# A change to a kernel

A Trainium2 kernel in raw Bass. Each change is traced through the code before it is run; then its result is given, and at the end why.

## The inputs

From the reference program:

~~~python
kernel_name = 'mk_prb_d2_jaxref_r8_f4cc2d'
~~~

The reference program's inputs, by name, type and shape:

~~~text
L0_attn_hidden_states: float32 [1, 1024, 512]
L0_attn_q_a_w: float32 [512, 192]
L0_attn_q_a_norm_w: float32 [192]
L0_attn_q_b_w: float32 [192, 6144]
L0_attn_kv_a_w: float32 [512, 128]
L0_attn_kv_a_norm_w: float32 [64]
L0_attn_kv_b_w: float32 [64, 8192]
L0_attn_o_w: float32 [4096, 512]
L0_attn_idx_wq_w: float32 [512, 2048]
L0_attn_idx_wk_w: float32 [512, 128]
L0_attn_idx_weights_w: float32 [512, 16]
L0_ffn_w1: float32 [1376, 512]
L0_ffn_w3: float32 [1376, 512]
L0_ffn_w2: float32 [512, 1376]
L0_ffn_lora_A1: float32 [16, 512]
L0_ffn_lora_B1: float32 [1376, 16]
L0_ffn_lora_A3: float32 [16, 512]
L0_ffn_lora_B3: float32 [1376, 16]
L0_ffn_lora_A2: float32 [16, 1376]
L0_ffn_lora_B2: float32 [512, 16]
L1_attn_Wq: float32 [512, 512]
L1_attn_Wkv: float32 [512, 256]
L1_attn_Wo: float32 [512, 512]
L1_attn_bo: float32 [512]
L1_ffn_inter_w: float32 [512, 2048]
L1_ffn_inter_b: float32 [2048]
L1_ffn_output_w: float32 [2048, 512]
L1_ffn_output_b: float32 [512]
~~~

## The kernel

This version passes the check below. Parts that the changes do not touch are left out, as marked.

~~~python
from contextlib import ExitStack
import numpy as np
import concourse.bass as bass
from concourse import mybir
F32 = mybir.dt.float32
F32R = mybir.dt.float32r
BF16 = mybir.dt.bfloat16
ALU = mybir.AluOpType
ACT = mybir.ActivationFunctionType
AX_X = mybir.AxisListType.X
P = 128
S = 1024
D = 512
ST = S // P
DT = D // P
HALF = 512
PAIR = 2 * P
EPS = 1e-5
H = 32
NOPE, ROPE, VD = 128, 64, 128
QKD = NOPE + ROPE
QR, KVR = 192, 64
QLOAD = ((0, 0, 0, P), (1, 0, P, QR), (1, QR - P, P, QR))
IH, ID, TOPK = 16, 128, 128
# ... lines 25 to 32 left out
START = 1
TAKEN = -3.0e38
MASK_OFF = [P * t * (t + 1) // 2 for t in range(ST + 1)]
def f32(ap):
    return ap.bitcast(F32)
class Ctx:
# ... lines 39 to 41 left out
    def sb(self, name, shape, dt=F32):
        return self.stack.enter_context(self.nc.sbuf_tensor(name, shape, dt))
    def sem(self, name):
        if name in Ctx.named:
            return Ctx.named[name]
        s = self.sem_stack.enter_context(self.nc.semaphore(name))
        self.mine.append(s)
        return s
    def sems(self, name, n):
        return [self.sem(f"{name}{i}") for i in range(n)]
    def begin(self):
        old = [s for c in Ctx.finished for s in c.mine]
# ... lines 54 to 71 left out
        for c in Ctx.finished:
            c.sem_stack.close()
        Ctx.finished = []
    def finish(self):
        Ctx.finished.append(self)
def names(prefix, plain, **counted):
    return [prefix + n for n in plain.split()] + [f"{prefix}{n}{i}" for n, k in counted.items() for i in range(k)]
INDEX_AND_NETWORK = names("ix_", "iqh_done iql_done wc_done scored fqkv_in fo_in f_turned fT_done folded rot_done abs_done "
                          "vo_done abs_out vo_out rot_passed", relu_done=2, added=2)
# ... lines 81 to 91 stand in the diff
LAYER1 += names("ga_", "scored max_done turned nt_done sel_done weighed ctx_done", q_in=3, k_in=3, shift_in=3, st_done=2,
                exp_done=2)
LAYER1 += names("t_", "bias_in bias_done x_ready w2h_done w2l_done h_done gh_done gl_done used summed x_done stored",
                w1_in=2, w2_in=4)
def reserve(nc, wanted):
    c = Ctx(nc, None)
    for n in wanted:
        Ctx.named[n] = c.sem(n)
# ... lines 100 to 107 left out
def pause(eng, sem, value, passed):
    eng.wait_ge(sem, START + value)
# ... lines 110 to 118 left out
def opening(nc, ce, later, ix, ps, ident, ident_d, strip, strip_d, x, x_dram, q_b_w, kv_b_w, o_w, wabs_d, wvo_d, idx, xnh, xnl,
            q_a_w, kv_a_w, wk_w, ww_w, qn_w, kvn_w, rope_t, xq, kh, kl, vst, ikh, ikl, aw, sg):
# ... lines 121 to 126 left out
    with ExitStack() as st:
        cf = Ctx(nc, st)
        wq = cf.sb("op_wq", [P, NS, 2, 2 * QKD])
# ... lines 130 to 156 left out
        (ident_in, strip_in, w_in, c_in, stat, var_done, std_done, rstd_done, xn_done, x_turned, xh_done, xl_done, wh_done,
         wl_done, w_turned, wT_done, folded, abs_done, vo_done, pe_copied, latted, lat_done, dve_step, ss_done, rms_done,
         tok_done, turned, hi_done, lo_done, vh_done) = (ce.sem("op_" + n) for n in names)
        x_in = ce.sems("op_x_in", ST)
        raw_in, abs_out, vo_out = (ce.sems("op_" + n, NS) for n in ("raw_in", "abs_out", "vo_out"))
        wo_in = ce.sems("op_wo_in", NO)
# ... lines 163 to 167 left out
        with nc.Block() as block:
            @block.sync
            def _(sp):
# ... lines 171 to 199 left out
                sp.dma_start(strip[:, :], strip_d).then_inc(strip_in, 16)
# ... lines 201 to 454 left out
def index_weights(cx, ce, wq_w):
    return dict(w=cx.sb("ix_w", [P, 2, DT, P]), wh=cx.sb("ix_wh", [P, 2, DT, P], F32R),
                wl=cx.sb("ix_wl", [P, 2, DT, P], F32R), raw_in=ce.sems("ix_raw_in", 2), wh_done=ce.sem("ix_wh_done"),
                wl_done=ce.sem("ix_wl_done"), projected=ce.sem("ix_projected"), w_v=wq_w.rearrange("(k p) (j a n) -> j p a k n", p=P, a=2, n=ID))
def index_queries(pe, ps, ix, xnh, xnl, a, piece):
    h, k = divmod(piece, DT)
    at = slice(max(h * HALF, P), (h + 1) * HALF)
# ... lines 462 to 536 left out
def index_scores(nc, ps, xnh, xnl, ix, ikh, ikl, aw, sg, idx, ident, q_b_w, kv_b_w, o_w, wabs_d, wvo_d,
                 fz):
    with ExitStack() as st:
        c = Ctx(nc, st)
        w, wh, wl, w_v = ix["w"], ix["wh"], ix["wl"], ix["w_v"]
        raw_in, wh_done, wl_done = ix["raw_in"], ix["wh_done"], ix["wl_done"]
# ... lines 543 to 548 left out
        iqh_done, iql_done, wc_done, scored = (
# ... lines 550 to 579 left out
        with nc.Block() as block:
# ... lines 581 to 706 left out
            def _(act):
# ... lines 708 to 724 left out
                def relus(i, a, more, last):
                    act.wait_ge(wc_done, START + i * 2 + a + 1)
                    for t in range(FIRST, ST):
# ... lines 728 to 744 left out
                        act.activation(r[:, u % 2, 0:W], slots[u % 2][:, 0:W], ACT.Relu,
                                       scale=awc[:, a, t:t + 1]).then_inc(relu_done[u % 2], 1)
# ... lines 747 to 785 left out
def lora_ffn(nc, tag, ps, ident, xnh, xnl, x, x_dram, fz, w2, A2, B2, beside, qm, qsems, first_weights, table_d, tables, top_done):
# ... lines 787 to 790 left out
    with ExitStack() as st:
# ... lines 792 to 823 left out
        with nc.Block() as block:
            @block.sync
            def _(sp):
# ... lines 827 to 830 left out
                def first(u):
# ... lines 832 to 942 left out
            def _(act):
# ... lines 944 to 975 left out
                def highs(k):
                    n = size[k]
                    gh, gl, w2h, w2l = late(k)
                    if k == 0:
                        act.wait_ge(wl_done, START + NU)
# ... lines 981 to 1012 left out
                for k in range(1, NC):
                    highs(k)
                    if k == 4:
                        act.wait_ge(qsems["raw_in"], START + 16)
                        act.copy(q_wh, wraw).then_inc(qsems["wh_done"], 1)
# ... lines 1018 to 1020 left out
            def _(pool):
                def low(u):
                    n = size[u // 2]
                    pool.wait_ge(wf_done, START + u + 1)
                    pool.wait_ge(wh_done, START + u + 1)
                    pool.tensor_tensor(split(wl[:, u % 4])[:, :, 0:n], split(wf[:, u % 4])[:, :, 0:n],
                                       split(f32(wh[:, u % 4]))[:, :, 0:n], ALU.subtract).then_inc(wl_done, 1)
# ... lines 1028 to 1053 left out
                pool.wait_ge(wl_done, START + 1)
                low(1)
                pool.wait_ge(wl_done, START + 2)
                low_b(3)
                low_a2(0)
                for u in range(NU):
                    if u + AHEAD < NU:
                        low(u + AHEAD)
                        pool.wait_ge(wl_done, START + u + AHEAD + 1)
# ... lines 1063 to 1075 left out
                for k in range(1, NC):
                    lows(k)
                    if k == 4:
                        pool.wait_ge(qsems["wh_done"], START + 1)
                        pool.tensor_tensor(q_wl, wraw, f32(q_wh), ALU.subtract).then_inc(qsems["wl_done"], 1)
            @block.vector
            def _(dve):
                beside(dve)
                dve.wait_ge(x_in, START + 16 * ST)
                for t in range(ST):
# ... lines 1086 to 1092 stand in the diff
    NT = 3
    CPH = 12
    NBUF = 3
    with ExitStack() as st:
        c = Ctx(nc, st)
        sm = [c.sb(f"{tag}_sm{k}", [P, (S, HALF)[k]]) for k in range(2)]
        p = [c.sb(f"{tag}_p{k}", [P, 2, (S, HALF)[k]]) for k in range(2)]
        nmax = c.sb(tag + "_nmax", [P, 4])
# ... lines 1101 to 1111 stand in the diff
        STEPS = [(0, j) for j in range(4)] + [(1, j) for j in range(8)]
        NSTEP = len(STEPS)
        AT = {14: (0, 1), 15: (2, 3), 16: (4,), 17: (5, 6), 18: (7,), 19: (8,), 20: (9, 10), 21: (11,)}
        sems = dict(scored=scored)
# ... lines 1116 to 1125 left out
        def run(step):
            for u in range(-AHEAD, 0):
                step(0, u, IT)
            for i in range(IT):
                for u in range(NU):
                    step(i, u, IT - 1 - i)
        def there(v, left):
            return v >= 0 and (v < NU or left > 0)
        def place(i, v):
            n = 2 * i + v // ST
            _, t, _, _ = unit(v % NU)
            return n % NBUF, t // 4, slice((t % 4) * P, (t % 4 + 1) * P)
        q = qwork["make"](c, sems)
        c.begin()
        with nc.Block() as block:
            @block.tensor
            def _(pe):
                qh, ql = qwork["bufs"]
                def scores(i, v):
                    a, t, kind, w = unit(v % NU)
                    q["ready"](pe, i, v)
                    if v >= 2 or i > 0:
                        pe.wait_ge(max_done, START + i * NU + v - 1)
                    at = slice(t * P, (t + 1) * P)
                    for j, (l, r) in enumerate(((qh, kh), (qh, kl), (ql, kh))):
# ... lines 1151 to 1154 left out
                    ins.then_inc(scored, 1)
                def turn(i, v):
                    _, t, kind, w = unit(v % NU)
                    pe.wait_ge(norm_done, START + i * NU + v + 1)
                    for n, j0, m in chunks_of(v):
                        if v >= 2 or i > 0:
                            pe.wait_ge(pt_done[n % NT], START + (i * 2 + v // ST) * (CPH // NT) + n // NT)
# ... lines 1162 to 1165 left out
                        ins.then_inc(turned, 1)
                def weigh(i, s):
                    half, j = STEPS[s]
                    off = max(j * P - half * HALF, 0)
                    if j == 0:
                        for n in range(NT):
                            pe.wait_ge(pt_done[n], START + (i * 2 + 2) * (CPH // NT))
                        if i * 2 + half:
                            pe.wait_ge(ctx_done, START + i * 2 + half)
# ... lines 1175 to 1178 left out
                    ins.then_inc(weighed, 1)
# ... lines 1180 to 1192 left out
                for u in range(NU, 22):
                    for s in AT[u]:
                        weigh(IT - 1, s)
            @block.vector
            def _(dve):
                def maximum(i, v):
                    a, t, kind, w = unit(v % NU)
                    dve.wait_ge(scored, START + i * NU + v + 1)
                    dve.tensor_tensor_reduce(out=sm[kind][:, 0:w], in0=slots[kind][:, 0:w],
                                             in1=maskb[:, MASK_OFF[t]:MASK_OFF[t + 1]],
                                             scale=-scale, scalar=3.0e38, op0=ALU.add, op1=ALU.min,
                                             accum_out=nmax[:, v % 4:v % 4 + 1]).then_inc(max_done, 1)
                def inverse(i, v):
                    k = v % 4
                    dve.wait_ge(exp_done, START + i * NU + v + 1)
                    dve.reciprocal(rinv[:, k:k + 1], rsum[:, k:k + 1]).then_inc(inv_done, 1)
                def keep(i, v):
                    buf, g, at = place(i, v)
                    for n, j0, m in chunks_of(v):
                        if n % NT:
                            dve.wait_ge(turned, START + (i * 2 + v // ST) * CPH + n + 1)
                            dve.tensor_copy(pt[g][:, buf, j0:j0 + m, at],
                                            bank4(ps, bank_t[n % NT])[:, 0:m]).then_inc(pt_done[n % NT], 1)
# ... lines 1216 to 1226 left out
            def _(act):
                def exponential(i, v):
                    a, t, kind, w = unit(v % NU)
                    act.wait_ge(max_done, START + i * NU + v + 1)
                    before = i * NU + v - 4
                    if before >= 0:
                        act.wait_ge(turned, START + before // ST * CPH + chunks_of(before % NU)[-1][0] + 1)
                    act.activation(p[kind][:, v // 2 % 2, 0:w], sm[kind][:, 0:w], ACT.Exp,
                                   bias=nmax[:, v % 4:v % 4 + 1], scale=-1.0,
                                   accum_out=rsum[:, v % 4:v % 4 + 1]).then_inc(exp_done, 1)
                def keep(i, v):
                    buf, g, at = place(i, v)
                    for n, j0, m in chunks_of(v):
                        if n % NT == 0:
                            if v % ST == 0 and i * 2 + v // ST >= NBUF:
                                act.wait_ge(weighed, START + ((i * 2 + v // ST - NBUF) // 2 + 1) * NSTEP)
                            act.wait_ge(turned, START + (i * 2 + v // ST) * CPH + n + 1)
                            act.copy(pt[g][:, buf, j0:j0 + m, at], bank4(ps, bank_t[n % NT])[:, 0:m]).then_inc(
                                pt_done[n % NT], 1)
# ... lines 1246 to 1253 stand in the diff
                    if u == 6 and i > 0:
                        take_ctx(i - 1, 1)
                    if there(u + 6, left):
                        exponential(i, u + 6)
# ... lines 1258 to 1262 left out
                take_ctx(IT - 1, 0)
                take_ctx(IT - 1, 1)
            @block.gpsimd
            def _(pool):
                def normalise(i, v):
                    a, t, kind, w = unit(v % NU)
                    pool.wait_ge(inv_done, START + i * NU + v + 1)
                    mine = p[kind][:, v // 2 % 2, 0:w]
                    pool.tensor_scalar(mine, mine, rinv[:, v % 4:v % 4 + 1], 1.0, ALU.mult, ALU.mult).then_inc(
                        norm_done, 1)
# ... lines 1273 to 1279 left out
            def _(sp):
                q["sp_first"](sp)
                for i in range(IT):
                    q["sp"](sp, i, IT - 1 - i)
                    if i == 0:
# ... lines 1285 to 1296 stand in the diff
    pieces = [(2, 0, 0), (4, 0, 1), (7, 1, 0), (10, 1, 1)]
    NPC = len(pieces)
    W_STEP = 12
    FIRST = 0
    bank_q = 7
# ... lines 1302 to 1306 left out
    def make(c, sems):
# ... lines 1308 to 1312 left out
        raw_in, tab_in, wh_done, wl_done = (qsems[n] for n in ("raw_in", "tab_in", "wh_done", "wl_done"))
        q_mm, q_evac, add_done, qh_done, q_lo_done = (
            c.sem("lq_" + n) for n in ("q_mm", "q_evac", "add_done", "qh_done", "q_lo_done"))
        scored = sems["scored"]
# ... lines 1317 to 1320 left out
        def of_step(u, left):
            return [k for k, (s, _, _) in enumerate(pieces) if s == u and left > 0]
        def pe_piece(pe, pair, k):
            _, a, g = pieces[k]
            n = pair * NPC + k
            pe.wait_ge(wl_done, START + pair + 1)
            if pair != FIRST:
                pe.wait_ge(q_evac, START + n)
            at = slice(g * HALF, (g + 1) * HALF)
            parts = ((wh[:, 0, a], xq[:, 0, at]), (wh[:, 0, a], xq[:, 2, at]), (wl[:, 0, a], xq[:, 0, at]),
                     (wh[:, 1, a], xq[:, 1, at]), (wl[:, 1, a], xq[:, 1, at]))
            for h, (left, right) in enumerate(parts):
# ... lines 1333 to 1335 left out
        def dve_piece(dve, pair, k):
# ... lines 1337 to 1341 left out
            at = slice(g * HALF, (g + 1) * HALF)
# ... lines 1343 to 1350 left out
        def act_high(act, pair, k):
            _, a, g = pieces[k]
            act.wait_ge(add_done, START + pair * NPC + k + 1)
            if pair > 0:
                act.wait_ge(scored, START + (pair - 1) * 2 * ST + (a + 1) * ST)
# ... lines 1356 to 1361 left out
        def act_weights(act, pair):
            act.wait_ge(raw_in, START + pair * 16 + 16)
            act.wait_ge(q_mm, START + pair * NPC)
            act.copy(wh, wraw).then_inc(wh_done, 1)
        def pool_weights(pool, pair):
            pool.wait_ge(wh_done, START + pair + 1)
            pool.tensor_tensor(wl, wraw, f32(wh), ALU.subtract).then_inc(wl_done, 1)
# ... lines 1369 to 1422 left out
        def sp_hook(sp, i, left):
            if left > 1:
                sp.wait_ge(wl_done, START + i + 2)
# ... lines 1426 to 1428 left out
        q.update(tables_free=tables_free, ready=ready, pe=pe_hook, dve=dve_hook, act=act_hook, pool=pool_hook, sp=sp_hook, pe_first=pe_first,
                 dve_first=dve_first, act_first=act_first, pool_first=pool_first, sp_first=sp_first)
# ... lines 1431 to 1433 left out
NB1 = 3
KR1 = 3 * HD1
KQ1 = 2 * KR1
UNITS1 = REP1 * ST
def loaded(g):
    return 16 * 6 * (g // NB1 + (2 if g % NB1 == 0 else 1))
def shift_group(sp, qst, nT, first, g):
    b = g % NB1
    sp.wait_ge(first["nt_done"], START + g + 1)
    for h in range(REP1):
        r0 = KQ1 + h % 2
        sp.dma_start(f32(qst[r0:r0 + 1, b, h // 2]).rearrange("o (t n) -> o t n", n=P),
                     nT[h * ST:(h + 1) * ST, g % 2]).then_inc(first["shift_in"][b], 16)
def load_group(sp, qkd, qst, kst, q_in, k_in, g, at=slice(0, S)):
    b = g % NB1
    q_v = qkd[:, 0:D, :].rearrange("l (g h a p) t -> g a l p h t", h=2, a=2, p=HD1)
    k_v = qkd[:, D:, :].rearrange("l (g p) t -> g l p t", p=HD1)
    for a in range(2):
        for r, l in enumerate((0, 0, 1)):
            r0 = KR1 * a + r * HD1
            sp.dma_start(f32(kst[r0:r0 + HD1, b, a, at]), k_v[g][l][:, at]).then_inc(k_in[b], 16)
        for r, l in enumerate((0, 1, 0)):
            r0 = KR1 * a + r * HD1
            sp.dma_start(f32(qst[r0:r0 + HD1, b, :, at]), q_v[g][a][l][:, :, at]).then_inc(q_in[b], 16)
OUT_SLOTS = 4
def load_outputs(sp, ctxn, ctx_d, wvo_d, raw_in, half, k):
    cr, wr = (ctxn[:, m:m + 2].rearrange("p m (h n) -> p (m h) n", h=2) for m in (0, 2))
    s = k % OUT_SLOTS
# ... lines 1462 to 1468 stand in the diff
    NT1 = NQ + 1
    KD = G1 * HD1
    NW = D + 2 * KD
    BLOCKS = [NQ] + list(range(NQ)) + [NQ + 1]
# ... lines 1473 to 1488 left out
    lows = [n for n, task in enumerate(tasks) if task[0] == "T"]
    with ExitStack() as st:
        cf = Ctx(nc, st)
        w = ahead["r"]
        wh_more = cf.sb("oq_wh", [P, 2, DT, P], F32R)
        wh = [t[:, k] for t in (ahead["h"], ahead["l"], wh_more) for k in range(2)]
# ... lines 1495 to 1501 left out
        norm = [raw[:, 0], raw[:, 1], sums[:, 0, 0:HALF], sums[:, 0, HALF:]]
        def four(t, m):
            return t[:, m:m + 2].rearrange("p m (h n) -> p (m h) n", h=2)
        ch, cl, oh_w, ol_w = four(oh, 0), four(oh, 2), four(ol, 0), four(ol, 2)
# ... lines 1506 to 1514 stand in the diff
        wq_v = wq.rearrange("(k p) n -> p k n", p=P)
        wkv_v = wkv.rearrange("(k p) (g e n) -> k e p g n", p=P, e=2, n=HD1)
        steps = [(half, k, k % NS, half * NK // NS + k // NS) for half in range(2) for k in range(NK)]
        c.begin()
        with nc.Block() as block:
            @block.sync
            def _(sp):
                def load_block(n):
                    m = BLOCKS[n]
                    if n >= 2:
                        sp.wait_ge(wl_done, START + n - 1)
# ... lines 1526 to 1528 left out
                        for k in range(DT):
                            sp.dma_start(w[:, n % 2, k].rearrange("p (g n) -> p g n", n=HD1),
                                         wkv_v[k][m - NQ]).then_inc(w_in[n % 2], 16)
                for half, k, s, u in steps:
# ... lines 1533 to 1538 stand in the diff
                for n, i in enumerate(lows):
                    _, m, h = tasks[i]
                    at = slice(h * HALF, (h + 1) * HALF)
                    sp.wait_ge(lo_done, START + n + 1)
                    for l, o in enumerate((oh, ol)):
# ... lines 1544 to 1554 stand in the diff
                    sp.wait_ge(stored[m], START + 64)
            @block.gpsimd
            def _(pool):
                def low_block(n):
                    pool.wait_ge(wh_done, START + n + 1)
                    at = slice(BLOCKS[n] * P, (BLOCKS[n] + 1) * P)
                    pool.tensor_tensor(wl[:, :, at], w[:, n % 2], f32(wh[BLOCKS[n]]), ALU.subtract).then_inc(wl_done, 1)
                for half, k, s, u in steps:
                    pool.wait_ge(split_done[s], START + u + 1)
                    pool.tensor_tensor(ol_w[:, s], wr[:, s], f32(oh_w[:, s]), ALU.subtract).then_inc(wvl_done[s], 1)
                    if (half, k) in SPLIT_AT:
# ... lines 1566 to 1578 stand in the diff
                    act.wait_ge(var_done, START + g + 1)
                    mine = std[:, 4 * g:4 * g + 4]
                    act.activation(mine, mine, ACT.Sqrt).then_inc(std_done, 1)
                def high_x(t):
                    act.wait_ge(turned, START + t + 1)
                    act.copy(xnh[:, :, t * P:(t + 1) * P], bank4(ps, t)).then_inc(xh_done, 1)
                def high_block(n):
                    act.wait_ge(w_in[n % 2], START + LANDED[n])
                    act.copy(wh[BLOCKS[n]], w[:, n % 2]).then_inc(wh_done, 1)
                def high(n):
                    kind, m, h = tasks[n]
                    act.wait_ge(done, START + n + 1)
                    if kind == "T":
                        act.copy(oh[:, m, h * HALF:(h + 1) * HALF], ps[:, n % 4, :]).then_inc(hi_done, 1)
                    else:
                        v = ps[:, n % 4, 0:KD].rearrange("p (g n) -> p g n", n=HD1)
                        act.copy(v32[:, m, :, 0:HD1], v).then_inc(hi_done, 1)
# ... lines 1596 to 1607 left out
                for n in range(len(tasks)):
# ... lines 1609 to 1614 left out
                    if n == LAST + 1:
                        act.wait_ge(first["turned"], START + 1)
                        act.copy(nT[:, 0], ps[0:UNITS1, 7, 0:P]).then_inc(first["nt_done"], 1)
# ... lines 1618 to 1620 left out
            def _(dve):
# ... lines 1622 to 1638 left out
                def normal(t):
                    if t >= 4:
                        dve.wait_ge(turned, START + t - 3)
                    dve.tensor_scalar(norm[t % 4], x[:, t], mv[:, t, 0:1], rstd[:, t:t + 1], ALU.subtract,
                                      ALU.mult).then_inc(xn_done, 1)
                def low_x(t):
                    dve.wait_ge(xh_done, START + t + 1)
                    at = slice(t * P, (t + 1) * P)
                    dve.tensor_tensor(xnl[:, :, at], bank4(ps, t), f32(xnh[:, :, at]), ALU.subtract).then_inc(xl_done, 1)
                def maximum(v):
                    h, t = units[v]
                    wide = (t + 1) * P
                    dve.wait_ge(first["scored"], START + v + 1)
                    if v >= 2:
                        dve.wait_ge(first["max_done"], START + v - 1)
                    dve.tensor_tensor_reduce(out=ctxn[:, v % 2, 0:wide], in0=slots[v % 2][:, 0:wide], in1=strip[:, S - wide:],
                                             scale=-1.0, scalar=3.0e38, op0=ALU.add, op1=ALU.min,
                                             accum_out=nmax[:, 0, h * ST + t:h * ST + t + 1]).then_inc(first["max_done"], 1)
                def low(n):
                    _, m, h = tasks[n]
                    dve.wait_ge(hi_done, START + n + 1)
                    at = slice(h * HALF, (h + 1) * HALF)
                    dve.tensor_tensor(ol[:, m, at], ps[:, n % 4, :], f32(oh[:, m, at]), ALU.subtract).then_inc(lo_done, 1)
# ... lines 1662 to 1672 stand in the diff
                        add(2 * (k - 2))
                        add(2 * (k - 2) + 1)
                    if k == 4:
                        measure(0)
# ... lines 1677 to 1707 left out
            def _(pe):
                def turn(t):
# ... lines 1710 to 1712 left out
                    ins.then_inc(turned, 1)
                def score(v):
                    h, t = units[v]
                    if v in (0, UNITS1 // 2):
                        pe.wait_ge(q_in[0], START + 96 * (v // (UNITS1 // 2) + 1))
                        pe.wait_ge(k_in[0], START + 96 * (v // (UNITS1 // 2) + 1))
                    if v >= 2:
                        pe.wait_ge(first["max_done"], START + v - 1)
                    wide = (t + 1) * P
                    for k0 in range(0, wide, HALF):
                        k1 = min(k0 + HALF, wide)
                        ins = pe.matmul(slots[v % 2][:, k0:k1], qst[0:KQ1, 0, h // 2, t * P:(t + 1) * P],
                                        kst[0:KQ1, 0, h % 2, k0:k1], start=True, stop=True)
                    ins.then_inc(first["scored"], 1)
                def task(n):
                    kind, m, h = tasks[n]
                    if n == 0:
                        pe.wait_ge(wl_done, START + len(BLOCKS))
# ... lines 1731 to 1733 left out
                    if n >= 4:
                        pe.wait_ge(hi_done, START + n - 3)
                        pe.wait_ge(lo_done, START + len([i for i in lows if i <= n - 4]))
                    for k in range(DT):
                        if kind == "T":
# ... lines 1739 to 1741 left out
                            if k == DT - 1:
                                ins.then_inc(done, 1)
                        else:
# ... lines 1745 to 1747 left out
                            if k == DT - 1:
                                ins.then_inc(done, 1)
# ... lines 1750 to 1761 left out
                for n in range(len(tasks)):
# ... lines 1763 to 1766 left out
                    if n == LAST:
                        pe.wait_ge(first["max_done"], START + UNITS1)
                        pe.transpose(ps[0:UNITS1, 7, 0:P], nmax[:, 0], ident[:, :]).then_inc(first["turned"], 1)
# ... lines 1770 to 1776 left out
def spread_scales(sp, g, inv_d, rest):
    csum, sums, inv_out = rest["csum"], rest["sums"], rest["inv_out"]
    sp.wait_ge(rest["inv_done"], START + g + 1)
    for half in range(2):
# ... lines 1781 to 1784 left out
    if g >= 4:
        sp.wait_ge(rest["norm_done"], START + g // 2 - 1)
    for h in range(REP1):
        for half in range(2):
# ... lines 1789 to 1792 left out
def invert_sums(dve, g, rest):
    dve.wait_ge(rest["sum_in"][g % 2], START + 16 * 2 * REP1 * (g // 2 + 1))
    dve.reciprocal(rest["csum"][:, g % 2], rest["csum"][:, g % 2]).then_inc(rest["inv_done"], 1)
def scale_heads(eng, k, ctxn, rest):
    eng.wait_ge(rest["scale_in"][k % 2], START + (k // 2 + 1) * 16 * 4 * REP1)
    eng.wait_ge(rest["ctx_in"][k % 2], START + 64 * (k // 2 + 1))
    eng.tensor_tensor(ctxn[:, k], ctxn[:, k], rest["sums"][:, k % 2], ALU.mult).then_inc(rest["norm_done"], 1)
# ... lines 1800 to 1803 left out
def load_first(sp, ahead, w1, k):
# ... lines 1805 to 1814 left out
def grouped_attention(nc, ps, ident, strip, qkd, raw_d, inv_d, v32, ctxn, qst, kst, q_in, k_in, rest, nmax, nT,
# ... lines 1816 to 1819 left out
    LEAD = 3
    SCALE = HD1 ** -0.5
    KQ = KQ1
    STEPS = [(0, j) for j in range(4)] + [(1, j) for j in range(8)]
    NSTEP = len(STEPS)
    UNITS = UNITS1
# ... lines 1826 to 1835 left out
    with ExitStack() as st:
# ... lines 1837 to 1840 left out
        scored, max_done, turned, nt_done = (first[n] for n in ("scored", "max_done", "turned", "nt_done"))
        shift_in = first["shift_in"]
        sel_done, weighed, ctx_done = (c.sem("ga_" + n) for n in ("sel_done", "weighed", "ctx_done"))
        st_done, exp_done = (c.sems("ga_" + n, 2) for n in ("st_done", "exp_done"))
# ... lines 1845 to 1847 left out
        with nc.Block() as block:
# ... lines 1849 to 1885 left out
            def _(pe):
# ... lines 1887 to 1939 left out
                for g in range(G1):
                    done = lead
                    for s in range(NSTEP):
                        later = g + 1 if s < NSTEP - LEAD else g + 2
                        first = done if s < NSTEP - LEAD else done - UNITS
# ... lines 1945 to 1972 left out
            def _(dve):
                def maximum(g, v):
# ... lines 1975 to 1983 left out
                    dve.tensor_tensor_reduce(out=sm[kind][:, 0:w], in0=slots[kind][:, 0:w], in1=strip[:, S - w:],
                                             scale=-1.0, scalar=3.0e38, op0=ALU.add, op1=ALU.min,
# ... lines 1986 to 1993 left out
            def _(act):
                def exponential(g, s, p):
# ... lines 1996 to 2001 left out
                    act.activation(pt[:, n % RING, 2 * p:2 * p + 2, off:HALF], ps[:, 2 * p:2 * p + 2, 0:q1 - q0], ACT.Exp,
                                   scale=SCALE).then_inc(exp_done[p], 1)
# ... lines 2004 to 2044 left out
def heads_and_ffn(nc, ps, xnh, xnl, x, ctxn, raw_d, inv_d, rest, wo, bo, w1, w2, b2_d, out_d, ahead):
# ... lines 2046 to 2048 left out
    with ExitStack() as st:
# ... lines 2050 to 2077 left out
        with nc.Block() as block:
            @block.sync
            def _(sp):
                def first(k):
# ... lines 2082 to 2209 left out
def top_keys(dve, c_sem, idx, maskb, strip):
# ... lines 2211 to 2220 left out
    dve.tensor_copy(maskb[:, 0:P], strip[:, S - P:]).then_inc(c_sem[0], 1)
    n += 1
    for tiles in ((7, 6), (5, 4), (3, 2), (1,)):
        M = len(tiles)
# ... lines 2225 to 2227 left out
        with dve.Fori(0, ROUNDS // 4) as r:
            for k in range(4):
                done = n + 2 * M * k
                for a, t in enumerate(tiles):
                    if k or a == 0:
                        pause(dve, c_sem[0], r * 8 * M + (done - M + a + 1 if k else n), c_sem[2])
                    dve.max(top8[:, a * 8:a * 8 + 8], row(t)).then_inc(c_sem[0], 1)
                for a, t in enumerate(tiles):
                    pause(dve, c_sem[0], r * 8 * M + (done + a + 1), c_sem[2])
# ... lines 2237 to 2243 left out
def two_layers(nc, ins, consts, out):
    ident_d, strip_d, rope_d, cos_d, sin_d = consts
    scratch = lambda name, shape, dt=F32: nc.dram_tensor(name, shape, dt, kind="Internal").ap()
    wabs_d = scratch("wabs_d", (H // 2, P, 2 * PAIR))
    wvo_d = scratch("wvo_d", (H // 2, P, D))
    ctx0_d = scratch("ctx0_d", (H // 2, P, S))
# ... lines 2250 to 2252 left out
    I = lambda n: ins[n]
    with ExitStack() as top:
        c = Ctx(nc, top)
        ps = top.enter_context(nc.psum_tensor("ps", [P, 8, HALF], F32))
        ident = c.sb("ident", [P, P])
        strip = c.sb("strip", [P, S])
        x = c.sb("x", [P, ST, D])
        idx = c.sb("idx", [P, MASK_OFF[ST]])
        Ctx.named = {}
        first_sems, attention_sems = reserve(nc, INDEX_AND_NETWORK), reserve(nc, ATTENTION0)
        layer1_sems = []
        cj = Ctx(nc, top)
        outs_in = cj.sems("oq_raw_in_", 4)
        Ctx.finished = []
        with ExitStack() as layer0:
            c0 = Ctx(nc, layer0)
            maskb = c0.sb("maskb", [P, MASK_OFF[ST]], BF16)
            kh = c0.sb("kh", [P, S], F32R)
            kl = c0.sb("kl", [P, S], F32R)
            vst = c0.sb("vst", [P, ST, KVR])
            xq = c0.sb("xq", [P, 3, S], F32R)
            qm = query_memory(c0)
            tables = (idx[:, 0:S], idx[:, S:2 * S])
            qsems = {n: c0.sem("lq_" + n) for n in ("raw_in", "tab_in", "wh_done", "wl_done")}
            with ExitStack() as early:
                ce = Ctx(nc, early)
# ... lines 2279 to 2281 left out
                found, top_passed, top_done = ce.sem("top_step"), ce.sem("top_passed"), ce.sem("top_done")
# ... lines 2283 to 2285 left out
                with ExitStack() as index:
                    cx = Ctx(nc, index)
# ... lines 2288 to 2292 left out
                    opening(nc, ce, (first_sems, attention_sems), ix, ps, ident, ident_d, strip, strip_d, x, x0_d, I("L0_attn_q_b_w"), I("L0_attn_kv_b_w"),
                            I("L0_attn_o_w"), wabs_d, wvo_d, idx, xnh, xnl, I("L0_attn_q_a_w"), I("L0_attn_kv_a_w"),
                            I("L0_attn_idx_wk_w"), I("L0_attn_idx_weights_w"), I("L0_attn_q_a_norm_w"),
                            I("L0_attn_kv_a_norm_w"), rope_d, xq, kh, kl, vst, ikh, ikl, aw, sg)
                    index_scores(nc, ps, xnh, xnl, ix, ikh, ikl, aw, sg, idx, ident, I("L0_attn_q_b_w"), I("L0_attn_kv_b_w"),
                                 I("L0_attn_o_w"), wabs_d, wvo_d, fz)
                lora_ffn(nc, "f0", ps, ident, xnh, xnl, x, x0_d, fz, I("L0_ffn_w2"), I("L0_ffn_lora_A2"), I("L0_ffn_lora_B2"),
                         lambda dve: top_keys(dve, (found, top8, top_passed, top_done), idx, maskb, strip), qm, qsems, wabs_d[0],
                         (cos_d, sin_d), tables, top_done)
            qwork = latent_queries(nc, ps, ident, xq, wabs_d, qm, qsems, tables)
            def renew(sp):
                retire(sp, ce)
                retire(sp, first_sems)
# ... lines 2306 to 2312 stand in the diff
            c1 = Ctx(nc, layer1)
            xnh = c1.sb("xnh1", [P, DT, S], F32R)
            xnl = c1.sb("xnl1", [P, DT, S], F32R)
            ca = Ctx(nc, layer1)
            ctxn = idx[:, 0:DT * S].rearrange("p (k n) -> p k n", k=DT)
            rest = dict(raw=ca.sb("raw", [P, 2, HALF]), csum=ca.sb("csum", [P, 2, 2, REP1 * HALF // P]),
                        sums=ca.sb("sums", [P, 2, S]))
            for name in ("inv_done", "norm_done", "inv_out"):
                rest[name] = ca.sem(name)
            for name in ("raw_out", "sum_in", "ctx_in", "scale_in"):
                rest[name] = ca.sems(name, 2)
            ahead = dict(r=ca.sb("ah_r", [P, 2, DT, P]), h=ca.sb("ah_h", [P, 2, DT, P], F32R),
                         l=ca.sb("ah_l", [P, 2, DT, P], F32R), high=ca.sem("ah_high"), low=ca.sem("ah_low"),
                         hidden=ca.sem("ah_hidden"),
                         b1=ca.sb("ah_b1", [P, F1 // P]), b1_in=ca.sem("ah_b1_in"))
            ahead["in"] = ca.sems("ah_in", 2)
            with ExitStack() as inner:
                ci = Ctx(nc, inner)
                v32 = ci.sb("v32", [P, ST, G1, 2 * HD1])
                qst = ci.sb("ga_qst", [P, NB1, 2, S], F32R)
                kst = ci.sb("ga_kst", [P, NB1, 2, S], F32R)
                nmax = ci.sb("ga_nmax", [P, 2, UNITS1])
                nT = idx[0:UNITS1, DT * S:DT * S + 2 * P].rearrange("p (k n) -> p k n", k=2)
                q_in, k_in = ca.sems("ga_q_in", NB1), ca.sems("ga_k_in", NB1)
                first = {n: ca.sem("ga_" + n) for n in ("scored", "max_done", "turned", "nt_done")}
# ... lines 2338 to 2344 stand in the diff
            heads_and_ffn(nc, ps, xnh, xnl, x, ctxn, raw_d, inv_d, rest, I("L1_attn_Wo"), I("L1_attn_bo"),
                          I("L1_ffn_inter_w"), I("L1_ffn_output_w"), I("L1_ffn_output_b"),
                          out.rearrange("b s d -> (b s) d"), ahead)
            ca.finish()
        layer1_sems[1].finish()
        c.finish()
        Ctx(nc, top).begin()
# ... lines 2352 to 2356 left out
def constants():
    ident = np.eye(P, dtype=np.float32)
    strip = np.zeros((P, S), np.float32)
    strip[:, S - P:] = np.where(np.arange(P)[:, None] >= np.arange(P)[None, :], 0.0, MASKED)
# ... lines 2361 to 2366 left out
    return {"c_ident": ident, "c_strip": strip, "c_rope": rope, "c_cosT": cosT, "c_sinT": sinT}
# ... lines 2368 to 2384 left out
~~~

## The check

Each version is built for the chip and then run in the instruction-level simulator with its race detector on. The run must end, and the outputs must be finite and agree with the reference within bounds. A version can fail by a data race, a semaphore race, a deadlock, NaN or inf, wrong values, a read of memory that it has not written, or a refusal by the build. The simulator fills memory that was never written with NaN and refuses most reads of bytes that still belong to an earlier tile.

## Change 1, to the kernel above

~~~diff
--- before.py
+++ after.py
@@ -81,11 +81,11 @@
 INDEX_AND_NETWORK += names("f0_", "zero b2_in b2_turned b2_high b2_low wf_done wh_done wl_done a2_high a2_low folded2 "
                            "w2f_done hidden h_done g_done gh_done gl_done w2h_done w2l_done used summed x_in x_done",
                            w2_in=2)
-ATTENTION0 = names("a0_", "scored max_done exp_done inv_done norm_done turned ctx_done weighed ctx_out", pt_done=3)
+ATTENTION0 = names("a0_", "scored max_done exp_done inv_done norm_done turned ctx_done weighed", pt_done=3, ctx_out=2)
 ATTENTION0 += names("lq_", "raw_in tab_in wh_done wl_done q_mm q_evac add_done qh_done q_lo_done")
 ATTENTION0 += names("oq_", "", raw_in_=4)
 TO_QUERIES = names("oq_", "x_done stat var_done std_done rstd_done xn_done turned xh_done xl_done wh_done wl_done done "
-                   "hi_done lo_done ones_done zero_a zero_b", split_done_=4, cl_done_=4, wvl_done_=4, used_=4, stored=5,
+                   "hi_done lo_done ones_done formed", split_done_=4, cl_done_=4, wvl_done_=4, used_=4, stored=5,
                    w_in=2)
 LAYER1 = names("", "inv_done norm_done inv_out", raw_out=2, sum_in=2, ctx_in=2, scale_in=2)
 LAYER1 += names("ah_", "high low hidden b1_in", **{"in": 2})
@@ -1086,7 +1086,7 @@
                     dve.wait_ge(summed, START + t + 1)
                     dve.tensor_tensor(x[:, t], ps[:, t, :], x[:, t], ALU.add).then_inc(x_done, 1)
         c.finish()
-def latent_attention(nc, tag, ps, maskb, scale, kh, kl, vst, qwork, ctx_d, load_first, renew):
+def latent_attention(nc, tag, ps, maskb, scale, kh, kl, vst, qwork, ctx_d, kept, load_first, renew):
     IT = H // 2
     NU = 2 * ST
     AHEAD = 7
@@ -1101,11 +1101,11 @@
         rsum = c.sb(tag + "_rsum", [P, 4])
         rinv = c.sb(tag + "_rinv", [P, 4])
         pt = [c.sb(f"{tag}_pt{g}", [P, NBUF, 4 * g + 4, HALF]) for g in range(2)]
-        ctxst = c.sb(tag + "_ctxst", [P, S])
+        ctxst = [c.sb(tag + "_ctxst", [P, HALF])[:, :], kept]
         (scored, max_done, exp_done, inv_done, norm_done, turned, ctx_done) = (
             c.sem(f"{tag}_{n}") for n in ("scored", "max_done", "exp_done", "inv_done", "norm_done", "turned", "ctx_done"))
         pt_done = c.sems(tag + "_pt_done", NT)
-        weighed, ctx_out = c.sem(tag + "_weighed"), c.sem(tag + "_ctx_out")
+        weighed, ctx_out = c.sem(tag + "_weighed"), c.sems(tag + "_ctx_out", 2)
         slots = [ps[:, 0:2, :].rearrange("p b n -> p (b n)"), ps[:, 2, :]]
         bank_t = (3, 4, 5)
         bank_c = 6
@@ -1246,8 +1246,8 @@
                 def take_ctx(i, half):
                     act.wait_ge(weighed, START + i * NSTEP + (4, NSTEP)[half])
                     if i > 0:
-                        act.wait_ge(ctx_out, START + i * 16)
-                    act.copy(ctxst[:, half * HALF:(half + 1) * HALF], ps[:, bank_c, :]).then_inc(ctx_done, 1)
+                        act.wait_ge(ctx_out[half], START + i * 16)
+                    act.copy(ctxst[half], ps[:, bank_c, :]).then_inc(ctx_done, 1)
                 def step(i, u, left):
                     if u == 0 and i > 0:
                         take_ctx(i - 1, 0)
@@ -1285,12 +1285,13 @@
                         renew(sp)
                     if i == IT - 1:
                         q["tables_free"](sp)
-                        sp.wait_ge(ctx_out, START + 16 * OUT_SLOTS)
+                        sp.wait_ge(ctx_out[0], START + 16 * OUT_SLOTS)
                         for k in range(OUT_SLOTS):
                             load_first(sp, k)
-                    sp.wait_ge(ctx_done, START + 2 * i + 2)
-                    sp.dma_start(ctx_d[i], ctxst[:, :]).then_inc(ctx_out, 16)
-                sp.wait_ge(ctx_out, START + 16 * IT)
+                    for half in range(2):
+                        sp.wait_ge(ctx_done, START + 2 * i + half + 1)
+                        sp.dma_start(ctx_d[i][:, half * HALF:(half + 1) * HALF], ctxst[half]).then_inc(ctx_out[half], 16)
+                sp.wait_ge(ctx_out[0], START + 16 * IT)
         c.finish()
 def latent_queries(nc, ps, ident, xq, wabs_d, qm, qsems, tables):
     cosT, sinT = tables
@@ -1462,7 +1463,7 @@
     sp.dma_start(cr[:, s], ctx_d[k][:, half * HALF:(half + 1) * HALF]).then_inc(raw_in[s], 16)
     sp.dma_start(wr[:, s], wvo_d[k]).then_inc(raw_in[s], 16)
 def outputs_to_queries(nc, c, ps, ident, x, ctx_d, wvo_d, raw_in, xnh, xnl, wq, wkv, qkd, v32, ctxn, raw, sums, qst, kst, q_in,
-                       k_in, strip, nmax, nT, first, ahead):
+                       k_in, strip, nmax, nT, first, ahead, ctx_out):
     NS = OUT_SLOTS
     NK = H // 2
     NQ = D // P
@@ -1506,9 +1507,9 @@
         cr, wr = four(ctxn, 0), four(ctxn, 2)
         slots = [ps[:, 4 + 2 * k:6 + 2 * k, :].rearrange("p b n -> p (b n)") for k in range(2)]
         names = ("x_done", "stat", "var_done", "std_done", "rstd_done", "xn_done", "turned", "xh_done", "xl_done",
-                 "wh_done", "wl_done", "done", "hi_done", "lo_done", "ones_done", "zero_a", "zero_b")
+                 "wh_done", "wl_done", "done", "hi_done", "lo_done", "ones_done", "formed")
         (x_done, stat, var_done, std_done, rstd_done, xn_done, turned, xh_done, xl_done, wh_done, wl_done, done,
-         hi_done, lo_done, ones_done, zero_a, zero_b) = (c.sem("oq_" + n) for n in names)
+         hi_done, lo_done, ones_done, formed) = (c.sem("oq_" + n) for n in names)
         split_done, cl_done, wvl_done, used = (
             c.sems(f"oq_{n}_", NS) for n in ("split_done", "cl_done", "wvl_done", "used"))
         stored, w_in = c.sems("oq_stored", NT1), c.sems("oq_w_in", 2)
@@ -1533,6 +1534,7 @@
                     if u:
                         sp.wait_ge(cl_done[s], START + u)
                         sp.wait_ge(wvl_done[s], START + u)
+                        sp.wait_ge(ctx_out[half], START + 16 * (k + 1))
                         load_outputs(sp, ctxn, ctx_d, wvo_d, raw_in, half, k)
                     if (half, k) in LOAD_AT:
                         load_block(LOAD_AT[half, k])
@@ -1544,11 +1546,11 @@
                         sp.dma_start(qkd[l][m * P:(m + 1) * P, at], f32(o[:, m, at])).then_inc(stored[m], 16)
                     if m == 0:
                         if h == 0:
-                            sp.wait_ge(zero_a, START + 2)
-                            sp.wait_ge(zero_b, START + 3)
+                            sp.wait_ge(formed, START + 4)
                         sp.wait_ge(stored[NQ], START + 32 * (h + 1))
                         sp.wait_ge(stored[0], START + 32 * (h + 1))
                         load_group(sp, qkd, qst, kst, q_in, k_in, 0, at)
+                sp.wait_ge(formed, START + 8)
                 load_group(sp, qkd, qst, kst, q_in, k_in, 1)
                 shift_group(sp, qst, nT, first, 0)
                 for m in range(1, NQ):
@@ -1566,13 +1568,13 @@
                         low_block(SPLIT_AT[half, k])
                     if (half, k) == (0, 5):
                         pool.memset(v32[:, :, :, HD1:], 1.0).then_inc(ones_done, 1)
-                    if (half, k) == (0, 7):
-                        pool.memset(f32(kst[:, :, 1]), 0.0).then_inc(zero_b, 1)
-                        pool.wait_ge(zero_b, START + 1)
-                        pool.memset(f32(kst[KQ1:KQ1 + 2, :, 1]), 1.0).then_inc(zero_b, 1)
-                        pool.wait_ge(zero_b, START + 2)
-                        pool.memset(f32(kst[KQ1:KQ1 + 1, :, 1]), 0.0).then_inc(zero_b, 1)
-                        pool.wait_ge(zero_b, START + 3)
+                for n, at in enumerate((slice(0, 1), slice(1, NB1))):
+                    pool.memset(f32(kst[:, at, :]), 0.0).then_inc(formed, 1)
+                    pool.wait_ge(formed, START + 4 * n + 1)
+                    pool.memset(f32(kst[KQ1:KQ1 + 1, at, 0]), 1.0).then_inc(formed, 1)
+                    pool.memset(f32(kst[KQ1:KQ1 + 2, at, 1]), 1.0).then_inc(formed, 1)
+                    pool.wait_ge(formed, START + 4 * n + 3)
+                    pool.memset(f32(kst[KQ1:KQ1 + 1, at, 1]), 0.0).then_inc(formed, 1)
             @block.scalar
             def _(act):
                 def root(g):
@@ -1662,11 +1664,6 @@
                 for half, k, s, u in steps:
                     dve.wait_ge(split_done[s], START + u + 1)
                     dve.tensor_tensor(cl[:, s], cr[:, s], f32(ch[:, s]), ALU.subtract).then_inc(cl_done[s], 1)
-                    if (half, k) == (0, 6):
-                        dve.memset(f32(kst[:, :, 0]), 0.0).then_inc(zero_a, 1)
-                    if (half, k) == (0, 8):
-                        dve.wait_ge(zero_a, START + 1)
-                        dve.memset(f32(kst[KQ1:KQ1 + 1, :, 0]), 1.0).then_inc(zero_a, 1)
                     if half == 0:
                         continue
                     if k in (2, 3):
@@ -2306,7 +2303,7 @@
                 for wanted in (TO_QUERIES, LAYER1):
                     layer1_sems.append(reserve(nc, wanted))
                     announce(sp, layer1_sems[-1])
-            latent_attention(nc, "a0", ps, maskb, QKD ** -0.5, kh, kl, vst, qwork, ctx0_d,
+            latent_attention(nc, "a0", ps, maskb, QKD ** -0.5, kh, kl, vst, qwork, ctx0_d, idx[:, DT * S:DT * S + HALF],
                              lambda sp, k: load_outputs(sp, idx[:, 0:DT * S].rearrange("p (k n) -> p k n", k=DT), ctx0_d, wvo_d,
                                                         outs_in, 0, k), renew)
         with ExitStack() as layer1:
@@ -2338,7 +2335,7 @@
                 first["shift_in"] = ca.sems("ga_shift_in", NB1)
                 outputs_to_queries(nc, ca, ps, ident, x, ctx0_d, wvo_d, outs_in, xnh, xnl, I("L1_attn_Wq"), I("L1_attn_Wkv"), qkd,
                                    v32, ctxn, rest["raw"], rest["sums"], qst, kst, q_in, k_in, strip, nmax, nT, first,
-                                   ahead)
+                                   ahead, [Ctx.named[f"a0_ctx_out{h}"] for h in range(2)])
                 grouped_attention(nc, ps, ident, strip, qkd, raw_d, inv_d, v32, ctxn, qst, kst, q_in, k_in, rest, nmax,
                                   nT, first, ahead, xnh, xnl, I("L1_ffn_inter_w"), I("L1_ffn_inter_b"),
                                   (attention_sems, layer1_sems[0]))
~~~

### Trace

1. The hunks, in order.
- Names: `a0_ctx_out` becomes `a0_ctx_out0`, `a0_ctx_out1`; `zero_a`, `zero_b` become `formed`.
- `latent_attention` gains `kept`.
- `ctxst` becomes two [128, 512] buffers: a local tile and `kept`; `ctx_out` becomes two semaphores.
- `take_ctx` waits on `ctx_out[half]` and writes `ctxst[half]` from PSUM bank 6.
- SP stores each half separately to `ctx_d[i]`; the final wait is on `ctx_out[0]` only.
- `outputs_to_queries` gains `ctx_out` and `formed`.
- SP waits on `ctx_out[half]` before `load_outputs` when `u` is nonzero.
- SP waits `formed >= START + 4` before group 0 and `START + 8` before group 1.
- The Pool memsets of `kst` move behind the loop, split by buffer (0, then 1 to 2).
- The VectorE memsets of `kst[:, :, 0]` go.
- The callers pass `idx[:, 2*... ]` as `kept = idx[:, DT*S:DT*S+HALF]` and the two named semaphores.

2. Where `kept` lies. `idx` has `MASK_OFF[8] = 128*36 = 4608` columns. `kept` is columns 4096 to 4608, which ends exactly at the edge. The `tables` use 0 to 2048 and `ctxn` 0 to 4096, so neither overlaps. Earlier users of those columns (`index_scores`, `top_keys`) belong to earlier blocks. ScalarE writes `kept` in `take_ctx(0, 1)` before SP first reads it, behind `ctx_done >= START + 2`. An fp32 SBUF output for a ScalarE copy out of PSUM is legal.

3. The `ctx_done` and `ctx_out` counts. ScalarE runs `take_ctx(i-1, 0)` at u = 0 and `take_ctx(i-1, 1)` at u = 6, so the increments come in the order (0,0), (0,1), (1,0) and so on. Copy (i, half) is number `2*i + half + 1`, which matches SP's wait. For i = 0 the waits are START+1 and START+2; for i = 15 they are START+31 and START+32. `take_ctx(i, half)` waits for `ctx_out[half] >= START + 16*i`, the store of trip i-1 from the same buffer. The store of trip i follows that copy, so each semaphore has one DMA in flight. The Trainium skill, DMA: Bandwidth & Descriptors, warns that two in-flight DMAs on one semaphore can satisfy a wait early; one per semaphore closes that.

4. Can the split store deadlock? SP in trip i runs `q["sp"]`, then waits for `ctx_done` 2i+1 and 2i+2. The old code waited for 2i+2 at the same place, so SP never blocks longer than before. `take_ctx(i, 0)` needs store (i-1, 0), issued in SP's previous trip. No cycle forms.

5. The early loads at i = 15. `sp.wait_ge(ctx_out[0], START + 64)` covers stores (0..3, half 0), and `load_first` reads `ctx_d[k][:, 0:512]` for k = 0..3. That is exactly what those stores wrote.

6. Store (15, 1) is left in flight at the end of the block: `ctx_out[1]` is not awaited there. It reads `kept` and writes `ctx_d[15][:, 512:1024]`. Who touches those bytes next?
- DRAM side: `steps` gives u = half*4 + k//4. For half 0, k < 4, u = 0 and the load was done in step 5. Every other step waits for `ctx_out[half] >= START + 16*(k+1)`. For (1, 15) that is START+256, the full count of 16 stores.
- SBUF side: `nT` is `idx[0:UNITS1, 4096:4352]`, inside `kept`. Its first printed write is `act.copy(nT[:, 0], ...)` behind `first["turned"]`, which follows `max_done >= START + UNITS1`, then `scored`, then `q_in[0]`/`k_in[0]` from `load_group`. SP issues `load_group` after the `steps` loop, hence after the START+256 wait. The write is ordered after the store's read.
- The local tile `ctxst[0]` is released at block end, and `ctx_out[0] >= START + 256` guards it.

7. Do the semaphores survive into the next block? Both are in `ATTENTION0`, so `Ctx.sem` returns them from `Ctx.named` and does not add them to the block's `mine`. `attention_sems` is handed to `grouped_attention`, after the START+256 wait. The reserve list grows by one name and `TO_QUERIES` shrinks by one. The bodies of `begin`, `retire` and `announce` are left out.

8. The new Pool memsets, n = 0, `at = 0:1`. The zero fill of `kst[:, 0:1, :]` gives formed = START+1, and the wait follows. Two memsets of 1.0 follow: row KQ1 of a = 0, and rows KQ1, KQ1+1 of a = 1. They touch different columns, and neither reads. The wait for START+3 needs both, then the zero on row KQ1 of a = 1 gives START+4. The result equals the old contents: a = 0 has a one in row KQ1, a = 1 a one in row KQ1+1. The start partition KQ1 and the row counts are those of the removed Pool lines; the value of HD1 is left out. Every overlapping Pool write pair has a wait, as the Trainium skill, GPSIMD Engine Reference, requires between Q7 cores.

9. n = 1, `at = 1:3`. The zero fill of buffers 1 and 2 is issued directly after increment number 4, with no wait between. Their bytes differ (buffer 0 against buffers 1 and 2), so there is no data overlap between these two. The wait START+5 needs all five, then 6 and 7, the wait START+7, then 8.

10. Can `sp.wait_ge(formed, START + 4)` be met by the wrong increment? Values 1 to 3 are fixed by Pool's wait. The fourth comes from the one-row zero or from the large fill of n = 1. The same page states that an instruction completes when all eight cores are done, and that each core starts the next instruction once it has finished its share of the previous one. The core that owns row KQ1 therefore runs its share of the fill after the one-row zero. The queue is FIFO per core, and an early completion of the fill does not follow from that. Even so, what waits behind START+4 is `load_group` for group 0, writing `kst` rows below KQ1 in buffer 0, which only the first fill (increment 1) overlaps. `score` reads `kst[0:KQ1, 0]`, which excludes row KQ1. The old code showed the same style of paired increments only with waits between them, so this wait is the least guarded point.

11. START+8 precedes group 1's load into buffer 1 and `shift_group`. All eight increments are required, so the value is unambiguous. Group 2 and the reads of rows KQ1, KQ1+1 come in `grouped_attention`, after this wait on SP.

12. The removed waits. `zero_a >= START+2` and `zero_b >= START+3` are replaced by the waits in steps 10 and 11. Does the late Pool position stall anything? Pool finishes its `steps` loop on `split_done`, which depends on SP's loads in its own `steps` loop, all issued before the `formed` wait. No cycle results.

13. Memory reuse. The smaller `ctxst` shifts nothing in layer 1, whose tiles are allocated after `layer0` closes. The in-flight store reads only `idx`, which lives in `top`. The `kst` fills now run later than before, further from any layer-0 user. SBUF use shrinks by 2 KiB per partition.

14. Weighing. The riskiest new access is the write to `nT` over `kept` while store (15, 1) might be reading; `sp.wait_ge(ctx_out[half], START + 16 * (k + 1))` at (1, 15) closes it through `load_group`, `score` and the transpose. The remaining possible fault is a semaphore race on `formed >= START + 4`, which per-core order makes unlikely. No certain fault was found, so the forecast is a pass.

Verdict before the run: it passes the check (chance of passing: 66 in 100).

### Result

The version failed with a data race.

~~~text
RaceCondition: Serialization hazard (Pool instruction with Q7 core 0 writing SBUF partitions 96-111 then Pool instruction with Q7 core 6 writing SBUF partitions 96-111): the earlier instruction is Pool instruction #635 and engine Pool is only synchronized with Pool instructions through #634 when the current instruction issues; two Q7 cores both reading, or both writing, the same 16 SBUF partitions at the same time can corrupt data and hang the Pool engine (seen on trn2 hardware). Make the Pool engine wait for the earlier instruction's completion before it issues the current one.
Earlier instruction:
I-13673 :  PL Memset wait:S[oq_formed]>=4 out=[dt.float32@ga_kst_set+590848:[[6144, 1], [1, 1024]]] mode=Const constant=0  update:S[oq_formed]++1
Current instruction:
I-13674 :  PL Memset out=[dt.float32@ga_kst_set+2048:[[6144, 128], [1, 4096]]] mode=Const constant=0  update:S[oq_formed]++1
~~~

## Trying a fix

The message names Pool #635 and the fill after it. The earlier output starts at element 590848 = 96 * 6144 + 1024, so it is `kst[KQ1:KQ1 + 1, at, 1]` in buffer 0, with `KQ1` = 96. Cores are counted from the operand's start partition, so core 0 writes partitions 96-111. The current output, +2048 over 128 partitions, is the fill for n = 1; there core 6 writes 96-111. The change's loop issues it with no wait for increment 4; step 10 wrongly gave both to one core. Disjoint buffers do not help. Pool must wait for `START + 4 * n + 4`. Placed at the end of the loop body, the wait also covers the last one-row memset, whose counterpart in the removed code was waited for by `zero_b`.

~~~diff
--- before.py
+++ after.py
@@ -1576,4 +1576,5 @@
                     pool.wait_ge(formed, START + 4 * n + 3)
                     pool.memset(f32(kst[KQ1:KQ1 + 1, at, 1]), 0.0).then_inc(formed, 1)
+                    pool.wait_ge(formed, START + 4 * n + 4)
             @block.scalar
             def _(act):
~~~

The fill for n = 1 now issues only after all four increments of n = 0, so no two cores share partitions 96-111. The two memsets of 1.0 both start at partition 96 and use one core mapping. Increment 5 now also comes after the four that SP counts. The counts remain 4 and 8, each reachable, and no space is added. The remaining risk is a fault in the split stores or the unawaited store (15, 1), hidden by this one. Chance of passing: 85 in 100.

The patched version passed the check.

The run confirms that a wait for increment 4 ends the hazard; the patched version was not run on a chip. It cures the fault and keeps the whole change, giving up the overlap of the one-row memset with the next fill. The wait after the last trip was not tested alone. By the same rule, a wait for `START + 4` at the head of the second trip would also order the reported pair; it would leave the last one-row memset without a wait on Pool.

## Why change 1 failed

The deciding rule comes from the message: two Q7 cores must not both write the same 16 partitions at once, whether or not their bytes are disjoint. The Trainium skill, GPSIMD Engine Reference, agrees that consecutive Pool instructions are no barrier between cores. Before the change, a `pool.wait_ge(zero_b, ...)` followed each `kst` memset on Pool. The message reports corruption and hangs seen on trn2; no chip run of this version is shown.

The trace in hindsight. Step 9 saw the pair and closed it wrongly: "Their bytes differ (buffer 0 against buffers 1 and 2), so there is no data overlap between these two." It assumed that only byte overlap needs ordering on Pool. The printed code showed the contrast: each removed `zero_b` memset had a wait behind it, while here a memset starting at `KQ1` met a 128-partition one with nothing between.

Step 10's sentence about "The core that owns row KQ1" fails as an ordering of the two writes. Its conclusion about the count still stands on the skill page's account: the fill completes only when all eight cores are done, and core 0 finishes the one-row zero before its share of the fill. The run reported no semaphore race on `formed`. In the patched version the question does not arise, since increment 5 now follows a wait for START+4. Step 14 therefore named the wrong remaining fault on Pool: the hazard was between the two writes, not in the count.

Step 8's "Every overlapping Pool write pair has a wait" counted bytes only, and the page it cites asks for that wait where an instruction reads partitions that a different core wrote. In step 1, `idx[:, 2*... ]` is a slip. The counts in steps 2, 3, 5 and 6 hold.

To carry over. When Pool instructions are reordered or merged into a loop, check every two that no completion wait separates, the last of one trip and the first of the next included. If different Q7 cores may both write, or both read, the same 16-partition group at the same time, as here with different start partitions, disjoint bytes do not clear them, and a completion wait or an explicit drain must stand between them.
